# A change to a kernel

A Trainium2 kernel in raw Bass. Each change is traced through the code before it is run; then its result is given, and at the end why.

## The inputs

From the reference program:

~~~python
kernel_name = 'mk_adaln_d1_jaxref_r8_d071d9'
_drawn_inputs = setup_inputs
def setup_inputs(seed: int=0):
    np.random.seed(seed)
    _w = jnp.asarray
    def _L0_attn_setup():
        import jax, jax.numpy as jnp
        import numpy as np
        BLOCK_H = 32
        BLOCK_W = 32
        N_FEAT = 512
        K_FEAT = 512
        key = jax.random.key(seed)
        k1, k2, k3 = jax.random.split(key, 3)
        data = jax.random.normal(k1, (4, 128, K_FEAT), dtype=jnp.float32)
        weight = jax.random.normal(k2, (N_FEAT, K_FEAT), dtype=jnp.float32) * 0.02
        nb, kb = (N_FEAT // BLOCK_H, K_FEAT // BLOCK_W)
        block_pattern = jax.random.randint(k3, (nb, kb), 0, 2, dtype=jnp.int32)
        mask = jnp.repeat(jnp.repeat(block_pattern, BLOCK_H, axis=0), BLOCK_W, axis=1)
        return {'data': data, 'weight': weight, 'mask': mask}
    _L0_attn_in = _L0_attn_setup()
    def _L0_ffn_setup():
        import jax, jax.numpy as jnp
        import numpy as np
        HIDDEN = 512
        INTER = 1376
        SPARSITY = 0.5
        def _ternary_weight(key, out_dim, in_dim, sparsity):
            k_mask, k_sign = jax.random.split(key)
            nonzero = jax.random.bernoulli(k_mask, 1.0 - sparsity, (out_dim, in_dim))
            sign = jnp.where(jax.random.bernoulli(k_sign, 0.5, (out_dim, in_dim)), 1.0, -1.0)
            return (nonzero * sign).astype(jnp.float32)
        key = jax.random.key(seed)
        kx, kg, ku, kd, ksg, ksu, ksd = jax.random.split(key, 7)
        x = jax.random.normal(kx, (4, 256, HIDDEN), dtype=jnp.float32)
        Wg = _ternary_weight(kg, INTER, HIDDEN, SPARSITY)
        Wu = _ternary_weight(ku, INTER, HIDDEN, SPARSITY)
        Wd = _ternary_weight(kd, HIDDEN, INTER, SPARSITY)
        ag = jax.random.uniform(ksg, (INTER,), dtype=jnp.float32, minval=0.5, maxval=1.5) / np.sqrt(HIDDEN)
        au = jax.random.uniform(ksu, (INTER,), dtype=jnp.float32, minval=0.5, maxval=1.5) / np.sqrt(HIDDEN)
        ad = jax.random.uniform(ksd, (HIDDEN,), dtype=jnp.float32, minval=0.5, maxval=1.5) / np.sqrt(INTER)
        return {'x': x, 'Wg': Wg, 'Wu': Wu, 'Wd': Wd, 'ag': ag, 'au': au, 'ad': ad}
    _L0_ffn_in = _L0_ffn_setup()
    _L0_c = _w((lambda *s: np.random.randn(*s).astype(np.float32) * 0.05)(2, 512))
    _L0_wmod = _w((lambda *s: np.random.randn(*s).astype(np.float32) * 0.05)(512, 6 * 512) * 512 ** (-0.5))
    _d = {'L0_attn_data': _L0_attn_in['data'], 'L0_attn_weight': _L0_attn_in['weight'], 'L0_attn_mask': _L0_attn_in['mask'], 'L0_ffn_Wg': _L0_ffn_in['Wg'], 'L0_ffn_Wu': _L0_ffn_in['Wu'], 'L0_ffn_Wd': _L0_ffn_in['Wd'], 'L0_ffn_ag': _L0_ffn_in['ag'], 'L0_ffn_au': _L0_ffn_in['au'], 'L0_ffn_ad': _L0_ffn_in['ad'], 'L0_c': _L0_c, 'L0_wmod': _L0_wmod}
    _x0 = _d['L0_attn_data']
    _d['L0_attn_data'] = jax.random.normal(jax.random.fold_in(jax.random.key(seed), 1), (2, 512, 512), dtype=_x0.dtype)
    del _x0
    return _d
def setup_inputs(seed=0):
    import zlib
    import numpy as np
    out = dict(_drawn_inputs(seed))
    spreads = {}
    factors = {'L0_ffn_ag': 3.044, 'L0_ffn_au': 3.55, 'L0_ffn_ad': 3.581}
    for name, (base, spread) in spreads.items():
        noise = np.random.default_rng([zlib.crc32(name.encode()), seed]).standard_normal(out[name].shape)
        drawn = base * np.exp(spread * noise) if base else spread * noise
        out[name] = jnp.asarray(drawn.astype(out[name].dtype))
    for name, factor in factors.items():
        out[name] = (out[name] * factor).astype(out[name].dtype)
    return out
~~~

## The kernel

This version passes the check below.

~~~python
from contextlib import ExitStack
import concourse.bass as bass
from concourse import mybir
F32 = mybir.dt.float32
F32R = mybir.dt.float32r
I32 = mybir.dt.int32
U16 = mybir.dt.uint16
U8 = mybir.dt.uint8
ALU = mybir.AluOpType
ACT = mybir.ActivationFunctionType
AX_X = mybir.AxisListType.X
P = 128
D = 512
KT = D // P
NB = 2
TT = 4
SEQ = TT * P
F = 1376
C = -(-F // P)
FT = F - (C - 1) * P
BLK = 32
NBLK = D // BLK
EPS = 1e-5
GATE_MIN = 0.25
STEPS = NB * C
LAG = 2
CHECKS_AT = {0: 1, 1: 2, 2: 2, 3: 2, 4: 1}
GROUPS = [(0, 3), (3, 6), (6, C)]
GROUP_OF = [g for g, (a, b) in enumerate(GROUPS) for _ in range(a, b)]
def gu_bank(s, u):
    return (2 * s + u + 2) % 3
def adaln_block(nc, x, att_w, att_mask, cond, mod_ln1, mod_ln2, mod_gate, w_gu, w_gu_tail, w_down,
                scales, scales_tail, down_scale, out):
    with ExitStack() as ctx:
        def sb(name, shape, dt=F32):
            return ctx.enter_context(nc.sbuf_tensor(name, shape, dt))
        def sem(name):
            return ctx.enter_context(nc.semaphore(name))
        xt = sb("xt", [P, NB * TT, D])
        xn = sb("xn", [P, TT, D])
        ht = sb("ht", [P, NB, KT, 2, SEQ], F32R)
        hbuf = sb("hbuf", [P, 2, SEQ])
        awork = sb("awork", [P, KT, D])
        maskt = sb("maskt", [P, KT, D], I32)
        wsplit = sb("wsplit", [P, KT * 2, D], F32R)
        modw = sb("modw", [P, 3, KT, D])
        rows = sb("rows", [P, 3, D])
        wffn = sb("wffn", [P, C, 3 * D])
        whi_gu = sb("whi_gu", [P, 2, 2 * D], F32R)
        whi_d2 = sb("whi_d2", [P, D], F32R)
        gscr = sb("gscr", [P, D])
        junk = sb("junk", [P, 3 * D], U8)
        scal = sb("scal", [P, C, 2])
        adb = sb("adb", [P, D])
        condt = sb("condt", [P, KT, NB])
        sc = sb("sc", [P, KT, BLK])
        ident = sb("ident", [P, P])
        blkones = sb("blkones", [P, P])
        sel = sb("sel", [P, NB])
        selb = sb("selb", [P, NB, P])
        oneplus = sb("oneplus", [P, 8])
        onecol = sb("onecol", [P, 1])
        msum = sb("msum", [P, KT, NBLK])
        keep = sb("keep", [P, KT, NBLK])
        modc = sb("modc", [P, 2, KT, 4])
        bns = sb("bns", [P, 2 * NB, TT, 6])
        mv = sb("mv", [P, 2 * NB, TT, 2])
        veps = sb("veps", [P, 2 * NB, TT])
        rstd = sb("rstd", [P, 2 * NB, TT])
        mhalf = sb("mhalf", [P, TT])
        chk = sb("chk", [P, C])
        flagv = sb("flagv", [P, len(GROUPS)])
        flags = sb("flags", [1, len(GROUPS)], I32)
        gates = maskt[:, :, :].bitcast(F32)
        silu_g = awork[:, 0:2, :]
        inner = awork[:, 2:4, :]
        def raw_gu(c, u, k):
            return wffn[:, c, (u * KT + k) * P:(u * KT + k + 1) * P]
        def raw_d(c):
            return wffn[:, c, 2 * D:3 * D]
        def whi_d(s):
            return wsplit[:, 6 + s % 3, :] if s % 3 < 2 else whi_d2[:, :]
        bank = [ctx.enter_context(nc.psum_tensor(f"bank{i}", [P, D], F32)) for i in range(8)]
        d_cond = sem("d_cond")
        d_x = [sem(f"d_x{t}") for t in range(NB * TT)]
        d_ln1 = [sem(f"d_ln1_{k}") for k in range(KT)]
        d_att = [sem(f"d_att{k}") for k in range(KT)]
        d_ln2 = [sem(f"d_ln2_{k}") for k in range(2)]
        d_gate = [sem(f"d_gate{k}") for k in range(2)]
        d_ffn = [sem(f"d_ffn{c}") for c in range(C)]
        d_small = sem("d_small")
        d_out = sem("d_out")
        zeroed = sem("zeroed")
        tail_zero = sem("tail_zero")
        ident_z = sem("ident_z")
        ident_ok = sem("ident_ok")
        consts_ok = sem("consts_ok")
        sel_ok = sem("sel_ok")
        selb_ok = sem("selb_ok")
        silu_c = sem("silu_c")
        rows_done = sem("rows_done")
        rows_copied = sem("rows_copied")
        cols_done = sem("cols_done")
        modc_ok = sem("modc_ok")
        gate_done = sem("gate_done")
        gate_a = sem("gate_a")
        gate_s = sem("gate_s")
        gate_m = sem("gate_m")
        gate_ok = sem("gate_ok")
        msum_ok = sem("msum_ok")
        blk_done = sem("blk_done")
        keep_ok = sem("keep_ok")
        masked = sem("masked")
        w_hi = sem("w_hi")
        w_lo = sem("w_lo")
        bn_done = sem("bn_done")
        stats_ok = sem("stats_ok")
        veps_ok = sem("veps_ok")
        rstd_ok = sem("rstd_ok")
        xn_ok = sem("xn_ok")
        xt_done = sem("xt_done")
        h_ok = sem("h_ok")
        h_hi = sem("h_hi")
        h_lo = sem("h_lo")
        att_done = sem("att_done")
        att_read = sem("att_read")
        x1_ok = sem("x1_ok")
        checked = sem("checked")
        flagv_ok = sem("flagv_ok")
        flag_done = sem("flag_done")
        flag_ok = sem("flag_ok")
        wgu_hi = sem("wgu_hi")
        wd_hi = sem("wd_hi")
        gate_mm = sem("gate_mm")
        up_mm = sem("up_mm")
        silu_ok = sem("silu_ok")
        inner_ok = sem("inner_ok")
        in_hi = sem("in_hi")
        in_lo = sem("in_lo")
        down_mm = sem("down_mm")
        acc_mm = sem("acc_mm")
        acc_read = sem("acc_read")
        out_ok = sem("out_ok")
        def wait_down(eng, s):
            if s % C == C - 1:
                eng.wait_ge(acc_mm, TT * (s // C + 1))
            else:
                eng.wait_ge(down_mm, s - s // C + 1)
        block = ctx.enter_context(nc.Block())
        @block.sync
        def _(sp):
            sp.dma_start(condt[:, :, :], cond).then_inc(d_cond, 16)
            for t in range(TT):
                sp.dma_start(xt[:, t, :], x[t * P:(t + 1) * P, :]).then_inc(d_x[t], 16)
            def load_ln1(k):
                sp.dma_start(modw[:, k // 2, 2 * (k % 2):2 * (k % 2) + 2, :], mod_ln1[k])\
                  .then_inc(d_ln1[k], 16)
                sp.dma_start(awork[:, k, :], att_w[k * P:(k + 1) * P, :]).then_inc(d_att[k], 16)
                sp.dma_start(maskt[:, k, :], att_mask[k * P:(k + 1) * P, :]).then_inc(d_att[k], 16)
            for k in range(KT - 1):
                load_ln1(k)
            for t in range(TT, 2 * TT):
                sp.dma_start(xt[:, t, :], x[t * P:(t + 1) * P, :]).then_inc(d_x[t], 16)
            load_ln1(KT - 1)
            sp.dma_start(modw[:, 2, :, :], mod_gate[0]).then_inc(d_gate[0], 16)
            for h in range(2):
                sp.wait_ge(rows_done, 2 * h + 2)
                sp.dma_start(modw[:, h, :, :], mod_ln2[h]).then_inc(d_ln2[h], 16)
            for c in range(C):
                if c < C - 1:
                    sp.dma_start(wffn[:, c, 0:2 * D], w_gu[c]).then_inc(d_ffn[c], 16)
                    sp.dma_start(raw_d(c), w_down[c * P:(c + 1) * P, :]).then_inc(d_ffn[c], 16)
                else:
                    sp.wait_ge(tail_zero, 1)
                    sp.dma_start(wffn[:, c, 0:2 * D].rearrange("p (n i) -> p n i", i=P)[:, :, 0:FT],
                                 w_gu_tail).then_inc(d_ffn[c], 16)
                    sp.dma_start(wffn[0:FT, c, 2 * D:3 * D], w_down[c * P:F, :])\
                      .then_inc(d_ffn[c], 16)
                if c == 4:
                    sp.wait_ge(rows_done, KT + 1)
                    sp.dma_start(modw[:, 2, :, :], mod_gate[1]).then_inc(d_gate[1], 16)
            for n in range(NB * TT):
                sp.wait_ge(out_ok, n + 1)
                sp.dma_start(out[n * P:(n + 1) * P, :], xt[:, n, :]).then_inc(d_out, 16)
            sp.wait_ge(d_out, 16 * NB * TT)
        @block.gpsimd
        def _(pool):
            pool.memset(ident[:, :], 0.0).then_inc(ident_z, 1)
            pool.memset(mhalf[:, :], -0.5).then_inc(ident_z, 1)
            pool.wait_ge(ident_z, 2)
            pool.affine_select(out=ident[:, :], in_=ident[:, :], compare_op=ALU.not_equal, fill=1.0,
                               base=0, pattern=[[-1, P]], channel_multiplier=1).then_inc(ident_ok, 1)
            def inverse_deviation(q):
                pool.wait_ge(stats_ok, TT * (q + 1))
                pool.tensor_scalar(veps[:, q, :], mv[:, q, :, 1], EPS, None, ALU.add)\
                    .then_inc(veps_ok, 1)
                pool.wait_ge(veps_ok, q + 1)
                pool.tensor_tensor(rstd[:, q, :], veps[:, q, :], mhalf[:, :], ALU.pow)\
                    .then_inc(rstd_ok, 1)
            def mask_weights(k):
                pool.wait_ge(d_att[k], 32)
                pool.wait_ge(keep_ok, k + 1)
                w = awork[:, k, :].rearrange("p (b i) -> p b i", i=BLK)
                pool.tensor_tensor(w, w, keep[:, k, :].unsqueeze(2).to_broadcast([P, NBLK, BLK]),
                                   ALU.mult).then_inc(masked, 1)
                pool.wait_ge(masked, k + 1)
                pool.wait_ge(w_hi, k + 1)
                pool.tensor_tensor(wsplit[:, 2 * k + 1, :], awork[:, k, :],
                                   wsplit[:, 2 * k, :].bitcast(F32), ALU.subtract).then_inc(w_lo, 1)
            def add_to_x(b, t):
                n = b * TT + t
                pool.wait_ge(att_read, n + 1)
                pool.tensor_tensor(xt[:, n, :], xt[:, n, :], xn[:, t, :], ALU.add).then_inc(x1_ok, 1)
            inverse_deviation(0)
            for k in range(KT):
                mask_weights(k)
                if k == KT - 2:
                    inverse_deviation(1)
            for b in range(NB):
                for t in range(TT):
                    add_to_x(b, t)
                inverse_deviation(2 + b)
            for t in range(TT):
                pool.wait_ge(acc_read, t + 1)
                pool.tensor_tensor(xt[:, t, :], xt[:, t, :], xn[:, t, :], ALU.add)\
                    .then_inc(out_ok, 1)
        @block.scalar
        def _(act):
            act.dma_start(scal[:, 0:C - 1, :], scales).then_inc(d_small, 16)
            act.wait_ge(zeroed, 2)
            act.dma_start(scal[0:FT, C - 1, :], scales_tail).then_inc(d_small, 16)
            act.dma_start(adb[:, :], down_scale.to_broadcast([P, D])).then_inc(d_small, 16)
            act.wait_ge(d_cond, 16)
            act.wait_ge(zeroed, 3)
            act.activation(sc[:, :, 0:NB], condt[:, :, :], ACT.Silu).then_inc(silu_c, 1)
            ROWS_BANK = [6, 6, 6, 6, 6, 2, 2, 3]
            ROWS_SLOT = [0, 1, 0, 1, 2, 0, 1, 2]
            def copy_rows(n):
                w = D // 2 if n < KT else D
                act.wait_ge(rows_done, n + 1)
                if n in (2, 3):
                    act.wait_ge(cols_done, n - 1)
                elif n in (5, 6):
                    act.wait_ge(cols_done, KT)
                elif n == 7:
                    act.wait_ge(gate_done, 2)
                act.activation(rows[:, ROWS_SLOT[n], 0:w], bank[ROWS_BANK[n]][:, 0:w], ACT.Copy)\
                   .then_inc(rows_copied, 1)
            def modulate(n):
                q, k = divmod(n, KT)
                layer, b = divmod(q, NB)
                act.wait_ge(xt_done, n + 1)
                act.wait_ge(modc_ok, k + 1 if layer == 0 else KT + 1 + k // 2)
                if n >= 2:
                    act.wait_ge(h_lo, n - 1)
                src = bank[4 + n % 2] if q < 2 else bank[n % 2] if q == 2 else bank[3]
                act.activation(hbuf[:, n % 2, :], src[:, :], ACT.Identity,
                               bias=modc[:, layer, k, 2 + b:3 + b],
                               scale=modc[:, layer, k, b:b + 1]).then_inc(h_ok, 1)
            def round_att(k):
                act.wait_ge(masked, k + 1)
                act.activation(wsplit[:, 2 * k, :], awork[:, k, :], ACT.Copy).then_inc(w_hi, 1)
            def check_chunk(c):
                act.wait_ge(d_ffn[c], 32)
                if c == C - 1:
                    act.wait_ge(tail_zero, 1)
                if c:
                    act.wait_ge(checked, c)
                low = wffn[:, c, :].bitcast(U16).rearrange("p (n h) -> p n h", h=2)[:, :, 0]
                act.activation(junk[:, :], low, ACT.Copy, accum_out=chk[:, c:c + 1])\
                   .then_inc(checked, 1)
            def round_gu(s):
                act.wait_ge(d_ffn[s % C], 32)
                if s >= 2:
                    act.wait_ge(up_mm, s - 1)
                act.activation(whi_gu[:, s % 2, :], wffn[:, s % C, 0:2 * D], ACT.Copy)\
                   .then_inc(wgu_hi, 1)
            def round_d(s):
                if s >= 3:
                    wait_down(act, s - 3)
                act.activation(whi_d(s), raw_d(s % C), ACT.Copy).then_inc(wd_hi, 1)
            for k in range(KT):
                copy_rows(k)
                modulate(k)
                round_att(k)
            for n in range(4, 8):
                modulate(n)
                if n == 5:
                    copy_rows(4)
            check_at = iter(range(C))
            copy_rows(5)
            copy_rows(6)
            for _ in range(GROUPS[0][1]):
                check_chunk(next(check_at))
            round_gu(0)
            for n in range(8, 12):
                modulate(n)
            for s in range(STEPS):
                if s + 1 < STEPS:
                    round_gu(s + 1)
                act.wait_ge(gate_mm, s + 1)
                if s == 0:
                    act.wait_ge(d_small, 48)
                if s >= 2:
                    act.wait_ge(inner_ok, s - 1)
                act.activation(silu_g[:, s % 2, :], bank[gu_bank(s, 0)][:, :], ACT.Silu,
                               scale=scal[:, s % C, 0:1]).then_inc(silu_ok, 1)
                round_d(s)
                for _ in range(CHECKS_AT.get(s, 0)):
                    c = next(check_at, None)
                    if c is not None:
                        check_chunk(c)
                if s == 3:
                    copy_rows(7)
                if 6 <= s < 10:
                    modulate(6 + s)
        @block.vector
        def _(dve):
            dve.memset(blkones[:, :], 0.0).then_inc(zeroed, 1)
            dve.memset(scal[:, C - 1, :], 0.0).then_inc(zeroed, 1)
            dve.memset(sc[:, :, :], 0.0).then_inc(zeroed, 1)
            dve.memset(oneplus[:, :], 0.0).then_inc(zeroed, 1)
            dve.wait_ge(zeroed, 4)
            for g in range(P // BLK):
                s = slice(g * BLK, (g + 1) * BLK)
                dve.memset(blkones[s, s], 1.0).then_inc(consts_ok, 1)
            dve.memset(onecol[:, :], 1.0).then_inc(consts_ok, 1)
            ones = oneplus[:, :].rearrange("p (g v b) -> p g v b", g=2, v=2)[:, :, 0, :]
            dve.memset(ones, 1.0).then_inc(consts_ok, 1)
            dve.memset(wffn[:, C - 1, :], 0.0).then_inc(tail_zero, 1)
            dve.wait_ge(ident_ok, 1)
            dve.tensor_reduce(sel[:, :], ident[:, :].rearrange("p (j r) -> p r j", r=BLK)[:, 0:NB, :],
                              AX_X, ALU.add).then_inc(sel_ok, 1)
            dve.wait_ge(sel_ok, 1)
            for b in range(NB):
                dve.tensor_copy(selb[:, b, :], sel[:, b:b + 1].to_broadcast([P, P]))\
                   .then_inc(selb_ok, 1)
            def stats(q, t):
                n = q * TT + t
                if q < 2:
                    dve.wait_ge(d_x[n], 16)
                else:
                    dve.wait_ge(x1_ok, n - NB * TT + 1)
                dve.bn_stats(bns[:, q, t, :], xt[:, n % (NB * TT), :]).then_inc(bn_done, 1)
                dve.wait_ge(bn_done, n + 1)
                dve.bn_aggr(mv[:, q, t, :], bns[:, q, t, :]).then_inc(stats_ok, 1)
            def normalise(q):
                dve.wait_ge(rstd_ok, q + 1)
                dve.wait_ge(stats_ok, TT * (q + 1))
                if q:
                    dve.wait_ge(xt_done, TT * q)
                if q >= 2:
                    dve.wait_ge(x1_ok, TT * (q - 1))
                for t in range(TT):
                    dve.tensor_scalar(xn[:, t, :], xt[:, q % NB * TT + t, :], mv[:, q, t, 0:1],
                                      rstd[:, q, t:t + 1], ALU.subtract, ALU.mult).then_inc(xn_ok, 1)
            def sum_mask(k):
                dve.wait_ge(d_att[k], 32)
                dve.tensor_reduce(msum[:, k, :], maskt[:, k, :].rearrange("p (b i) -> p b i", i=BLK),
                                  AX_X, ALU.add).then_inc(msum_ok, 1)
            def keep_blocks(k):
                dve.wait_ge(blk_done, k + 1)
                dve.tensor_scalar(keep[:, k, :], bank[7][:, 0:NBLK], 0.0, None, ALU.is_gt)\
                   .then_inc(keep_ok, 1)
            def mod_columns(n):
                dve.wait_ge(cols_done, n + 1)
                dve.wait_ge(consts_ok, 6)
                if n < KT:
                    dve.tensor_tensor(modc[:, 0, n, :], bank[7][:, 0:4], oneplus[:, 0:4], ALU.add)\
                       .then_inc(modc_ok, 1)
                else:
                    k = 2 * (n - KT)
                    dve.tensor_tensor(modc[:, 1, k:k + 2, :],
                                      bank[3][:, 0:8].rearrange("p (k v) -> p k v", v=4),
                                      oneplus[:, :].rearrange("p (k v) -> p k v", v=4), ALU.add)\
                       .then_inc(modc_ok, 1)
            def split(n):
                q, k = divmod(n, KT)
                b = q % NB
                dve.wait_ge(h_ok, n + 1)
                if q >= 2:
                    dve.wait_ge(att_done, TT * (b + 1))
                dve.tensor_copy(ht[:, b, k, 0, :], hbuf[:, n % 2, :]).then_inc(h_hi, 1)
                dve.wait_ge(h_hi, n + 1)
                dve.tensor_tensor(ht[:, b, k, 1, :], hbuf[:, n % 2, :],
                                  ht[:, b, k, 0, :].bitcast(F32), ALU.subtract).then_inc(h_lo, 1)
            def guard_gate(n, src):
                dve.wait_ge(gate_done, n + 1)
                dve.wait_ge(msum_ok, KT)
                half_sign, gate = gscr[:, :], gates[:, n, :]
                if n:
                    dve.wait_ge(gate_m, n)
                dve.tensor_scalar(half_sign, src[:, :], 0.0, 0.5, ALU.is_ge, ALU.subtract)\
                   .then_inc(gate_s, 1)
                dve.wait_ge(gate_s, n + 1)
                dve.scalar_tensor_tensor(gate, half_sign, 2.0, src[:, :], ALU.mult, ALU.mult)\
                   .then_inc(gate_a, 1)
                dve.wait_ge(gate_a, n + 1)
                dve.scalar_tensor_tensor(gate, gate, GATE_MIN, half_sign, ALU.max, ALU.mult)\
                   .then_inc(gate_m, 1)
                dve.wait_ge(gate_m, n + 1)
                if n >= 2:
                    dve.wait_ge(d_small, 48)
                    dve.tensor_tensor(gates[:, n, :], gates[:, n, :], adb[:, :], ALU.mult)\
                       .then_inc(gate_ok, 1)
            def gate_linear(b, t):
                n = b * TT + t
                dve.wait_ge(att_done, n + 1)
                dve.wait_ge(gate_m, b + 1)
                dve.wait_ge(xt_done, TT * NB + TT * b)
                if b:
                    dve.wait_ge(x1_ok, TT)
                dve.scalar_tensor_tensor(xn[:, t, :], bank[4 * b + t][:, :], 2.0, gates[:, b, :],
                                         ALU.mult, ALU.mult).then_inc(att_read, 1)
            def flag_vector(g):
                a, z = GROUPS[g]
                dve.wait_ge(checked, z)
                dve.tensor_reduce(flagv[:, g:g + 1], chk[:, a:z], AX_X, ALU.max)\
                   .then_inc(flagv_ok, 1)
            def read_flag(g):
                dve.wait_ge(flag_done, g + 1)
                dve.tensor_scalar(flags[0:1, g:g + 1], bank[3][0:1, 0:1], 0.0, None, ALU.is_gt)\
                   .then_inc(flag_ok, 1)
            def ffn_inner(s):
                c = s % C
                if s == 0:
                    dve.wait_ge(d_small, 48)
                dve.wait_ge(up_mm, s + 1)
                dve.wait_ge(silu_ok, s + 1)
                if s >= 2:
                    dve.wait_ge(in_lo, s - 1)
                dve.scalar_tensor_tensor(inner[:, s % 2, :], bank[gu_bank(s, 1)][:, :],
                                         scal[:, c, 1:2], silu_g[:, s % 2, :],
                                         ALU.mult, ALU.mult).then_inc(inner_ok, 1)
                dve.wait_ge(inner_ok, s + 1)
                if s >= 3:
                    wait_down(dve, s - 3)
                hi, lo = wsplit[:, 2 * (s % 3), :], wsplit[:, 2 * (s % 3) + 1, :]
                dve.tensor_copy(hi, inner[:, s % 2, :]).then_inc(in_hi, 1)
                dve.wait_ge(in_hi, s + 1)
                dve.tensor_tensor(lo, inner[:, s % 2, :], hi.bitcast(F32), ALU.subtract)\
                   .then_inc(in_lo, 1)
            def gate_ffn(b, t):
                n = b * TT + t
                dve.wait_ge(acc_mm, n + 1)
                dve.wait_ge(gate_ok, b + 1)
                dve.wait_ge(xt_done, 4 * TT)
                if b:
                    dve.wait_ge(out_ok, TT)
                dve.scalar_tensor_tensor(xn[:, t, :], bank[4 + t][:, :], 2.0, gates[:, 2 + b, :],
                                         ALU.mult, ALU.mult).then_inc(acc_read, 1)
            for t in range(TT):
                stats(0, t)
            normalise(0)
            mod_columns(0)
            sum_mask(0)
            keep_blocks(0)
            for k in range(KT):
                split(k)
                if k + 1 < KT:
                    mod_columns(k + 1)
                    sum_mask(k + 1)
                    keep_blocks(k + 1)
                if k == 1:
                    for t in range(TT):
                        stats(1, t)
                if k == 2:
                    normalise(1)
            split(4)
            split(5)
            guard_gate(0, bank[6])
            gate_linear(0, 0)
            gate_linear(0, 1)
            gate_linear(0, 2)
            gate_linear(0, 3)
            split(6)
            stats(2, 0)
            stats(2, 1)
            split(7)
            stats(2, 2)
            stats(2, 3)
            mod_columns(4)
            mod_columns(5)
            normalise(2)
            guard_gate(1, bank[2])
            flag_vector(0)
            read_flag(0)
            for n in range(8, 12):
                split(n)
            for s in range(STEPS):
                if s == 0:
                    for t in range(TT):
                        gate_linear(1, t)
                if s == 2:
                    read_flag(1)
                if s == 5:
                    guard_gate(3, bank[3])
                    read_flag(2)
                ffn_inner(s)
                if s == 0:
                    stats(3, 0)
                    stats(3, 1)
                if s == 1:
                    stats(3, 2)
                    stats(3, 3)
                    flag_vector(1)
                if s == 2:
                    normalise(3)
                if s == 4:
                    guard_gate(2, bank[3])
                    flag_vector(2)
                if 6 <= s < 10:
                    split(6 + s)
                if s == C + LAG - 1:
                    for t in range(TT):
                        gate_ffn(0, t)
            for t in range(TT):
                n = TT + t
                gate_ffn(1, t)
                dve.wait_ge(acc_read, n + 1)
                dve.tensor_tensor(xt[:, n, :], xt[:, n, :], xn[:, t, :], ALU.add).then_inc(out_ok, 1)
        @block.tensor
        def _(pe):
            def mod_rows(n, w, src, dst):
                if n == 0:
                    pe.wait_ge(silu_c, 1)
                for j in range(KT):
                    last = pe.matmul(dst[32 * j:32 * (j + 1), 0:w], sc[:, j, :], src(j), start=True, stop=True)
                last.then_inc(rows_done, 1)
            def rows_ln1(k):
                pe.wait_ge(d_ln1[k], 16)
                if k:
                    pe.wait_ge(rows_copied, k)
                m = modw[:, k // 2, 2 * (k % 2):2 * (k % 2) + 2, :].rearrange("p a n -> p (a n)")
                mod_rows(k, D // 2, lambda j: m[:, j * (D // 2):(j + 1) * (D // 2)], bank[6])
            def columns(n, slot, ntile, dst):
                pe.wait_ge(sel_ok, 1)
                for i in range(ntile * 2):
                    last = pe.matmul(dst[:, NB * i:NB * (i + 1)], rows[:, slot, i * P:(i + 1) * P],
                                     sel[:, :], start=True, stop=True)
                last.then_inc(cols_done, 1)
            def columns_ln1(k):
                pe.wait_ge(rows_copied, k + 1)
                if k:
                    pe.wait_ge(keep_ok, k)
                columns(k, k % 2, 1, bank[7])
            def mask_blocks(k):
                pe.wait_ge(msum_ok, k + 1)
                pe.wait_ge(consts_ok, 6)
                pe.wait_ge(modc_ok, k + 1)
                pe.matmul(bank[7][:, 0:NBLK], blkones[:, :], msum[:, k, :], start=True, stop=True)\
                  .then_inc(blk_done, 1)
            def transposes(n):
                q, k = divmod(n, KT)
                dst = bank[4 + n % 2] if q < 2 else bank[n % 2] if q == 2 else bank[3]
                if k == 0:
                    pe.wait_ge(xn_ok, TT * (q + 1))
                if q == 2 and k < 2:
                    pe.wait_ge(att_read, k + 1)
                elif q == 3:
                    pe.wait_ge(h_ok, n)
                elif n >= 2:
                    pe.wait_ge(h_ok, n - 1)
                for t in range(TT):
                    last = pe.transpose(dst[:, t * P:(t + 1) * P], xn[:, t, k * P:(k + 1) * P],
                                        ident[:, :])
                last.then_inc(xt_done, 1)
            def linear(b, k, t):
                if t == 0:
                    pe.wait_ge(h_lo, TT * b + k + 1)
                    if b == 0:
                        pe.wait_ge(w_lo, k + 1)
                if b == 1 and k == 0:
                    if t < 2:
                        pe.wait_ge(h_ok, 7 + t)
                    elif t == 2:
                        pe.wait_ge(gate_a, 1)
                    else:
                        pe.wait_ge(keep_ok, KT)
                for part in range(2):
                    for wpart in range(2):
                        last = pe.matmul(bank[4 * b + t][:, :],
                                         ht[:, b, k, part, t * P:(t + 1) * P],
                                         wsplit[:, 2 * k + wpart, :],
                                         start=(k == 0 and part == 0 and wpart == 0),
                                         stop=(k == KT - 1 and part == 1 and wpart == 1))
                if k == KT - 1:
                    last.then_inc(att_done, 1)
            def gate_all(b, slot, dst):
                pe.wait_ge(selb_ok, NB)
                pe.matmul(dst[:, :], selb[:, b, :], rows[:, slot, :], start=True, stop=True)\
                  .then_inc(gate_done, 1)
            def flag_sum(g):
                pe.wait_ge(flagv_ok, g + 1)
                pe.matmul(bank[3][0:1, 0:1], flagv[:, g:g + 1], onecol[:, :], start=True, stop=True)\
                  .then_inc(flag_done, 1)
            general = []
            def load_flag(g):
                pe.wait_ge(flag_ok, g + 1)
                general.append(pe.value_load(flags[0:1, g:g + 1], min_val=0, max_val=1))
            def gate_up(s):
                b, c = divmod(s, C)
                pe.wait_ge(wgu_hi, s + 1)
                def products(u, k, native):
                    dst = bank[gu_bank(s, u)]
                    if c == 0 and u == 0:
                        pe.wait_ge(h_lo, TT * (2 + b) + k + 1)
                    w = whi_gu[:, s % 2, (u * KT + k) * P:(u * KT + k + 1) * P]
                    for part in range(2):
                        h = ht[:, b, k, part, :]
                        if native:
                            w, h = raw_gu(c, u, k), h.bitcast(F32)
                        last = pe.matmul(dst[:, :], w, h, start=(k == 0 and part == 0),
                                         stop=(k == KT - 1 and part == 1))
                    return last
                if s == 0:
                    pe.wait_ge(gate_a, 2)
                elif s == 1:
                    pe.wait_ge(h_ok, 12)
                else:
                    pe.wait_ge(inner_ok, s - 1)
                yes = general[GROUP_OF[c]]
                with pe.If(yes):
                    for k in range(KT):
                        last = products(0, k, True)
                    last.then_inc(gate_mm, 1)
                with pe.Else():
                    for k in range(KT):
                        last = products(0, k, False)
                    last.then_inc(gate_mm, 1)
                if s == 0:
                    pe.wait_ge(h_ok, 11)
                else:
                    pe.wait_ge(silu_ok, s)
                with pe.If(yes):
                    for k in range(KT):
                        last = products(1, k, True)
                    last.then_inc(up_mm, 1)
                with pe.Else():
                    for k in range(KT):
                        last = products(1, k, False)
                    last.then_inc(up_mm, 1)
            def down(s):
                b, c = divmod(s, C)
                pe.wait_ge(in_lo, s + 1)
                pe.wait_ge(wd_hi, s + 1)
                def products(t, native):
                    for part in range(2):
                        h = wsplit[:, 2 * (s % 3) + part, t * P:(t + 1) * P]
                        w = whi_d(s)
                        if native:
                            h, w = h.bitcast(F32), raw_d(c)
                        last = pe.matmul(bank[4 + t][:, :], h, w, start=(c == 0 and part == 0),
                                         stop=(c == C - 1 and part == 1))
                    if c == C - 1:
                        last.then_inc(acc_mm, 1)
                    elif t == TT - 1:
                        last.then_inc(down_mm, 1)
                if c == 0:
                    if b == 0:
                        pe.wait_ge(att_read, 2 * TT)
                    else:
                        pe.wait_ge(acc_read, TT)
                with pe.If(general[GROUP_OF[c]]):
                    for t in range(TT):
                        products(t, True)
                with pe.Else():
                    for t in range(TT):
                        products(t, False)
            rows_ln1(0)
            columns_ln1(0)
            mask_blocks(0)
            pe.wait_ge(ident_ok, 1)
            for n in range(3):
                transposes(n)
            for k in range(KT):
                linear(0, k, 0)
                if k == KT - 1:
                    transposes(4)
                    transposes(5)
                    pe.wait_ge(d_gate[0], 16)
                    pe.wait_ge(rows_copied, 4)
                    mod_rows(4, D, lambda j: modw[:, 2, j, :], bank[6])
                else:
                    rows_ln1(k + 1)
                linear(0, k, 1)
                if k == KT - 1:
                    transposes(6)
                else:
                    columns_ln1(k + 1)
                linear(0, k, 2)
                if k == KT - 1:
                    transposes(7)
                    pe.wait_ge(rows_copied, 5)
                    gate_all(0, 2, bank[6])
                else:
                    mask_blocks(k + 1)
                linear(0, k, 3)
                if k == 0:
                    transposes(3)
            for k in range(KT):
                for t in range(TT):
                    linear(1, k, t)
                    if (k, t) == (0, 3):
                        pe.wait_ge(d_ln2[0], 16)
                        pe.wait_ge(att_read, 3)
                        mod_rows(5, D, lambda j: modw[:, 0, j, :], bank[2])
                    if (k, t) == (1, 1):
                        pe.wait_ge(rows_copied, 6)
                        pe.wait_ge(att_read, 4)
                        columns(4, 0, 2, bank[3])
                        pe.wait_ge(d_ln2[1], 16)
                        mod_rows(6, D, lambda j: modw[:, 1, j, :], bank[2])
                    if (k, t) == (2, 0):
                        pe.wait_ge(rows_copied, 7)
                        pe.wait_ge(modc_ok, KT + 1)
                        columns(5, 1, 2, bank[3])
                        gate_all(1, 2, bank[2])
                    if (k, t) == (3, 0):
                        transposes(8)
                        transposes(9)
                    if (k, t) == (3, 2):
                        transposes(10)
            transposes(11)
            pe.wait_ge(modc_ok, KT + 2)
            flag_sum(0)
            load_flag(0)
            for s in range(STEPS + LAG):
                if s == GROUPS[1][0]:
                    load_flag(1)
                if s == GROUPS[2][0]:
                    load_flag(2)
                if s == 5:
                    pe.wait_ge(gate_a, 3)
                    gate_all(1, 2, bank[3])
                if s < STEPS:
                    gate_up(s)
                if s == 2:
                    flag_sum(1)
                if s == 5:
                    pe.wait_ge(gate_a, 4)
                    flag_sum(2)
                if s >= LAG:
                    down(s - LAG)
                if s == 3:
                    pe.wait_ge(d_gate[1], 16)
                    mod_rows(7, D, lambda j: modw[:, 2, j, :], bank[3])
                if s == 4:
                    pe.wait_ge(rows_copied, 8)
                    gate_all(0, 2, bank[3])
                if 6 <= s < 10:
                    transposes(6 + s)
def kernel(L0_attn_data, L0_attn_weight, L0_attn_mask, L0_ffn_Wg, L0_ffn_Wu, L0_ffn_Wd, L0_ffn_ag,
           L0_ffn_au, L0_ffn_ad, L0_c, L0_wmod):
    import numpy as np
    from concourse import bacc
    from concourse.bass_utils import run_bass_kernel_spmd
    def c_(a):
        return np.ascontiguousarray(a)
    x = np.asarray(L0_attn_data)
    shape = x.shape
    nf = C - 1
    wmod = np.asarray(L0_wmod).reshape(KT, P, 6, D)
    def ln_weights(scale, shift):
        w = wmod[:, :, [scale, shift], :].reshape(KT, P, 2, KT, P)
        return w.transpose(3, 1, 0, 2, 4)
    gu = np.stack([np.asarray(L0_ffn_Wg), np.asarray(L0_ffn_Wu)])
    gu_full = gu[:, :nf * P].reshape(2, nf, P, KT, P).transpose(1, 4, 0, 3, 2)
    gu_tail = gu[:, nf * P:].reshape(2, FT, KT, P).transpose(3, 0, 2, 1)
    sc = np.stack([np.asarray(L0_ffn_ag), np.asarray(L0_ffn_au)])
    ln2 = ln_weights(4, 3).reshape(2, 2, P, KT, 2 * P).transpose(0, 2, 3, 1, 4)
    arrays = {
        "x": c_(x.reshape(NB * SEQ, D)),
        "att_w": c_(np.asarray(L0_attn_weight).T),
        "att_mask": c_(np.asarray(L0_attn_mask).T),
        "cond": c_(np.asarray(L0_c).T.reshape(KT, P, NB).transpose(1, 0, 2)),
        "mod_ln1": c_(ln_weights(1, 0).reshape(KT, P, 2, D)),
        "mod_ln2": c_(ln2.reshape(2, P, KT, D)),
        "mod_gate": c_(wmod[:, :, [2, 5], :].transpose(2, 1, 0, 3)),
        "w_gu": c_(gu_full.reshape(nf, P, 2 * D)),
        "w_gu_tail": c_(gu_tail.reshape(P, 2 * KT, FT)),
        "w_down": c_(np.asarray(L0_ffn_Wd).T),
        "scales": c_(sc[:, :nf * P].reshape(2, nf, P).transpose(2, 1, 0)),
        "scales_tail": c_(sc[:, nf * P:].T),
        "down_scale": c_(np.asarray(L0_ffn_ad).reshape(1, D)),
    }
    nc = bacc.Bacc("TRN2", target_bir_lowering=False, num_devices=1)
    args = [nc.dram_tensor(f"in_{name}", a.shape, mybir.dt.from_np(a.dtype), kind="ExternalInput").ap()
            for name, a in arrays.items()]
    args.append(nc.dram_tensor("out_0", (NB * SEQ, D), F32, kind="ExternalOutput").ap())
    adaln_block(nc, *args)
    r = run_bass_kernel_spmd(nc, [{f"in_{name}": a for name, a in arrays.items()}], core_ids=[0])
    return r.results[0]["out_0"].reshape(shape)
~~~

## The check

Each version is built for the chip and then run in the instruction-level simulator with its race detector on. The run must end, and the outputs must be finite and agree with the reference within bounds. A version can fail by a data race, a semaphore race, a deadlock, NaN or inf, wrong values, a read of memory that it has not written, or a refusal by the build. The simulator fills memory that was never written with NaN and refuses most reads of bytes that still belong to an earlier tile. The race detector takes semaphore waits and drains, with what follows from them, as order. Queue order serves between TensorE's matmuls and transposes, except in the row-tile case below; on another engine it does not order a compute instruction's write after an earlier compute instruction's read, whatever the distance. It also counts as data races, when nothing orders them, two engines on one PSUM bank and 32-partition quadrant, reads included; two matmuls from different row tiles of one tiling mode into one bank and quadrant; and two Pool instructions in which different Q7 cores both read or both write the same 16 partitions, the cores being counted from each operand's start partition. A wait on an engine's compute instruction covers its earlier compute instructions. Most reads of SBUF or PSUM bytes last written under another tensor's name are refused, padding included.

## Change 1, to the kernel above

~~~diff
--- before.py
+++ after.py
@@ -85,6 +85,7 @@
         d_x = [sem(f"d_x{t}") for t in range(NB * TT)]
         d_ln1 = [sem(f"d_ln1_{k}") for k in range(KT)]
         d_att = [sem(f"d_att{k}") for k in range(KT)]
+        d_mask = [sem(f"d_mask{k}") for k in range(KT)]
         d_ln2 = [sem(f"d_ln2_{k}") for k in range(2)]
         d_gate = [sem(f"d_gate{k}") for k in range(2)]
         d_ffn = [sem(f"d_ffn{c}") for c in range(C)]
@@ -152,16 +153,20 @@
             sp.dma_start(condt[:, :, :], cond).then_inc(d_cond, 16)
             for t in range(TT):
                 sp.dma_start(xt[:, t, :], x[t * P:(t + 1) * P, :]).then_inc(d_x[t], 16)
-            def load_ln1(k):
+            def load_att(k):
+                sp.dma_start(maskt[:, k, :], att_mask[k * P:(k + 1) * P, :]).then_inc(d_mask[k], 16)
+                sp.dma_start(awork[:, k, :], att_w[k * P:(k + 1) * P, :]).then_inc(d_att[k], 16)
                 sp.dma_start(modw[:, k // 2, 2 * (k % 2):2 * (k % 2) + 2, :], mod_ln1[k])\
                   .then_inc(d_ln1[k], 16)
-                sp.dma_start(awork[:, k, :], att_w[k * P:(k + 1) * P, :]).then_inc(d_att[k], 16)
-                sp.dma_start(maskt[:, k, :], att_mask[k * P:(k + 1) * P, :]).then_inc(d_att[k], 16)
+            def load_x(t):
+                sp.dma_start(xt[:, t, :], x[t * P:(t + 1) * P, :]).then_inc(d_x[t], 16)
             for k in range(KT - 1):
-                load_ln1(k)
-            for t in range(TT, 2 * TT):
-                sp.dma_start(xt[:, t, :], x[t * P:(t + 1) * P, :]).then_inc(d_x[t], 16)
-            load_ln1(KT - 1)
+                load_att(k)
+            load_x(TT)
+            load_x(TT + 1)
+            load_att(KT - 1)
+            load_x(TT + 2)
+            load_x(TT + 3)
             sp.dma_start(modw[:, 2, :, :], mod_gate[0]).then_inc(d_gate[0], 16)
             for h in range(2):
                 sp.wait_ge(rows_done, 2 * h + 2)
@@ -198,7 +203,7 @@
                 pool.tensor_tensor(rstd[:, q, :], veps[:, q, :], mhalf[:, :], ALU.pow)\
                     .then_inc(rstd_ok, 1)
             def mask_weights(k):
-                pool.wait_ge(d_att[k], 32)
+                pool.wait_ge(d_att[k], 16)
                 pool.wait_ge(keep_ok, k + 1)
                 w = awork[:, k, :].rearrange("p (b i) -> p b i", i=BLK)
                 pool.tensor_tensor(w, w, keep[:, k, :].unsqueeze(2).to_broadcast([P, NBLK, BLK]),
@@ -229,7 +234,6 @@
             act.dma_start(scal[:, 0:C - 1, :], scales).then_inc(d_small, 16)
             act.wait_ge(zeroed, 2)
             act.dma_start(scal[0:FT, C - 1, :], scales_tail).then_inc(d_small, 16)
-            act.dma_start(adb[:, :], down_scale.to_broadcast([P, D])).then_inc(d_small, 16)
             act.wait_ge(d_cond, 16)
             act.wait_ge(zeroed, 3)
             act.activation(sc[:, :, 0:NB], condt[:, :, :], ACT.Silu).then_inc(silu_c, 1)
@@ -280,9 +284,10 @@
                     wait_down(act, s - 3)
                 act.activation(whi_d(s), raw_d(s % C), ACT.Copy).then_inc(wd_hi, 1)
             for k in range(KT):
+                round_att(k)
                 copy_rows(k)
                 modulate(k)
-                round_att(k)
+            act.dma_start(adb[:, :], down_scale.to_broadcast([P, D])).then_inc(d_small, 16)
             for n in range(4, 8):
                 modulate(n)
                 if n == 5:
@@ -355,7 +360,7 @@
                     dve.tensor_scalar(xn[:, t, :], xt[:, q % NB * TT + t, :], mv[:, q, t, 0:1],
                                       rstd[:, q, t:t + 1], ALU.subtract, ALU.mult).then_inc(xn_ok, 1)
             def sum_mask(k):
-                dve.wait_ge(d_att[k], 32)
+                dve.wait_ge(d_mask[k], 16)
                 dve.tensor_reduce(msum[:, k, :], maskt[:, k, :].rearrange("p (b i) -> p b i", i=BLK),
                                   AX_X, ALU.add).then_inc(msum_ok, 1)
             def keep_blocks(k):
@@ -451,21 +456,21 @@
                                          ALU.mult, ALU.mult).then_inc(acc_read, 1)
             for t in range(TT):
                 stats(0, t)
+            sum_mask(0)
+            keep_blocks(0)
             normalise(0)
             mod_columns(0)
-            sum_mask(0)
-            keep_blocks(0)
             for k in range(KT):
+                if k + 1 < KT:
+                    sum_mask(k + 1)
+                if k >= 1:
+                    stats(1, k - 1)
                 split(k)
                 if k + 1 < KT:
+                    keep_blocks(k + 1)
                     mod_columns(k + 1)
-                    sum_mask(k + 1)
-                    keep_blocks(k + 1)
-                if k == 1:
-                    for t in range(TT):
-                        stats(1, t)
-                if k == 2:
-                    normalise(1)
+            stats(1, 3)
+            normalise(1)
             split(4)
             split(5)
             guard_gate(0, bank[6])
@@ -541,13 +546,13 @@
                 last.then_inc(cols_done, 1)
             def columns_ln1(k):
                 pe.wait_ge(rows_copied, k + 1)
-                if k:
-                    pe.wait_ge(keep_ok, k)
+                pe.wait_ge(keep_ok, k + 1)
                 columns(k, k % 2, 1, bank[7])
             def mask_blocks(k):
                 pe.wait_ge(msum_ok, k + 1)
                 pe.wait_ge(consts_ok, 6)
-                pe.wait_ge(modc_ok, k + 1)
+                if k:
+                    pe.wait_ge(modc_ok, k)
                 pe.matmul(bank[7][:, 0:NBLK], blkones[:, :], msum[:, k, :], start=True, stop=True)\
                   .then_inc(blk_done, 1)
             def transposes(n):
@@ -576,7 +581,7 @@
                     elif t == 2:
                         pe.wait_ge(gate_a, 1)
                     else:
-                        pe.wait_ge(keep_ok, KT)
+                        pe.wait_ge(modc_ok, KT)
                 for part in range(2):
                     for wpart in range(2):
                         last = pe.matmul(bank[4 * b + t][:, :],
@@ -667,37 +672,40 @@
                 with pe.Else():
                     for t in range(TT):
                         products(t, False)
+            def gate_rows():
+                pe.wait_ge(d_gate[0], 16)
+                pe.wait_ge(rows_copied, KT)
+                mod_rows(4, D, lambda j: modw[:, 2, j, :], bank[6])
+            def first_gate():
+                pe.wait_ge(rows_copied, 5)
+                gate_all(0, 2, bank[6])
+            mask_blocks(0)
             rows_ln1(0)
             columns_ln1(0)
-            mask_blocks(0)
             pe.wait_ge(ident_ok, 1)
-            for n in range(3):
-                transposes(n)
+            transposes(0)
+            transposes(1)
+            mask_blocks(1)
+            transposes(2)
+            between = {
+                (0, 0): [lambda: rows_ln1(1)],
+                (0, 1): [lambda: columns_ln1(1)],
+                (0, 2): [lambda: mask_blocks(2)],
+                (0, 3): [lambda: transposes(3)],
+                (1, 0): [lambda: rows_ln1(2)],
+                (1, 1): [lambda: columns_ln1(2)],
+                (1, 2): [lambda: mask_blocks(3)],
+                (2, 0): [lambda: rows_ln1(3)],
+                (2, 1): [lambda: columns_ln1(3)],
+                (3, 0): [lambda: transposes(4), lambda: transposes(5), gate_rows],
+                (3, 1): [lambda: transposes(6)],
+                (3, 2): [lambda: transposes(7), first_gate],
+            }
             for k in range(KT):
-                linear(0, k, 0)
-                if k == KT - 1:
-                    transposes(4)
-                    transposes(5)
-                    pe.wait_ge(d_gate[0], 16)
-                    pe.wait_ge(rows_copied, 4)
-                    mod_rows(4, D, lambda j: modw[:, 2, j, :], bank[6])
-                else:
-                    rows_ln1(k + 1)
-                linear(0, k, 1)
-                if k == KT - 1:
-                    transposes(6)
-                else:
-                    columns_ln1(k + 1)
-                linear(0, k, 2)
-                if k == KT - 1:
-                    transposes(7)
-                    pe.wait_ge(rows_copied, 5)
-                    gate_all(0, 2, bank[6])
-                else:
-                    mask_blocks(k + 1)
-                linear(0, k, 3)
-                if k == 0:
-                    transposes(3)
+                for t in range(TT):
+                    linear(0, k, t)
+                    for more in between.get((k, t), []):
+                        more()
             for k in range(KT):
                 for t in range(TT):
                     linear(1, k, t)
~~~

### Trace

1. The hunks in order.
- New semaphores `d_mask[k]`.
- SP: `load_ln1` becomes `load_att` (mask to `d_mask`, weight to `d_att`, then `mod_ln1`), and the second half of `x` is loaded around `load_att(3)`.
- Pool: `mask_weights` waits `d_att[k]` 16 instead of 32.
- ACT: the `adb` DMA moves after the first loop, and `round_att(k)` moves ahead of `copy_rows(k)` and `modulate(k)`.
- DVE: `sum_mask` waits `d_mask[k]` 16. `sum_mask(0)`/`keep_blocks(0)` move before `normalise(0)`, `stats(1, t)` is spread over the splits, `keep_blocks` goes ahead of `mod_columns`, and `normalise(1)` follows the loop.
- PE: `columns_ln1` waits `keep_ok` k+1, `mask_blocks` waits `modc_ok` k, and `linear(1,0,3)` waits `modc_ok` 4.
- PE: `mask_blocks` runs one to two trips earlier, and the interleaving becomes the `between` table.

2. Loads. Is each counter met by one meaning only? `d_mask[k]` receives one DMA of 16 and is awaited at 16. `d_att[k]` now receives only the weight DMA and is awaited at 16. The Trainium skill's DMA page says the full 16 means all data has landed, so both waits are whole. Pool no longer waits for the mask, but `mask_weights` does not read `maskt`, and `keep_ok` follows `msum_ok`, which follows `d_mask`. `guard_gate` later overwrites `maskt` after `msum_ok` 4, and DVE itself waited on all four `d_mask`. Closed.

3. `adb`. Is 48 on `d_small` still reached before its readers? Three DMAs of 16 remain on ACT, the last after ACT's first loop. The readers wait 48: `ffn_inner(0)`, `guard_gate` with n >= 2, and the first Silu of `gate_up`. The DMA sits earlier on ACT than that Silu. The count is sound provided ACT leaves its first loop.

4. Bank 7. The new order per k is mask sum, `keep_blocks` read, columns, `mod_columns` read. `mask_blocks(1)` waits `modc_ok` 1, so the columns of k=0 have been read. `columns_ln1(1)` waits `keep_ok` 2, so the mask sum of k=1 has been read. `mask_blocks(3)` waits `modc_ok` 3 and `columns_ln1(3)` waits `keep_ok` 4. The last reader is now `mod_columns(3)`, and `linear(1,0,3)`, the next writer of bank 7, waits `modc_ok` 4. No bank conflict.

5. Other buffers touched by the reorder. `rows` slots: `copy_rows(2)` waits `cols_done` 1 and `copy_rows(3)` waits `cols_done` 2, so slots 0 and 1 are released by their column matmuls. Bank 6: `rows_ln1(k)` waits `rows_copied` k. `xn`: `normalise(1)` waits `xt_done` 4 before overwriting, and `transposes(3)` delivers that count. `wsplit[:, 2*k, :]` is written after `masked` k+1 and read by Pool after `w_hi` k+1. `mask_blocks(0)` has its `blkones` from `consts_ok` 6 and its `msum` from `msum_ok` 1. No unordered access is seen.

6. Progress, first trip. PE issues `mask_blocks(0)` after `msum_ok` 1. DVE reaches `sum_mask(0)` after `stats(0, 0..3)`, then `keep_blocks(0)`, giving `keep_ok` 1. Pool runs `inverse_deviation(0)` with `stats_ok` 4, then `mask_weights(0)`. It raises `masked` to 1 and waits `w_hi` 1. ACT has issued Silu and now meets `round_att(0)`, which gives `w_hi` 1; then `copy_rows(0)` (`rows_done` 1). PE `columns_ln1(0)` follows, DVE `mod_columns(0)` gives `modc_ok` 1, and `modulate(0)` gives `h_ok` 1. The first trip closes.

7. Trip k=1. DVE does `sum_mask(1)` and `split(0)` (`h_ok` 1), then `keep_blocks(1)`, which needs `blk_done` 2. PE issues `mask_blocks(1)` after `transposes(1)`, on `modc_ok` 1, and neither transpose of that stretch waits on `h_ok`. So `keep_ok` 2, `masked` 2, `w_hi` 2, `rows_copied` 2, `cols_done` 2, `modc_ok` 2 and `h_ok` 2 follow.

8. Trip k=2. DVE: `sum_mask(2)`, `stats(1, 0)` (`stats_ok` 5), `split(1)` on `h_ok` 2, and `keep_blocks(2)` on `blk_done` 3. PE's `mask_blocks(2)` sits after `linear(0,0,2)`, with `modc_ok` 2 and `msum_ok` 3. Pool does `mask_weights(2)`: `masked` 3, then `w_lo` 3 once ACT's `round_att(2)` raises `w_hi` to 3. ACT goes on with `copy_rows(2)` and `modulate(2)`, giving `h_ok` 3. DVE, after `mod_columns(2)`, does `sum_mask(3)`, `stats(1, 1)` (`stats_ok` 6), `split(2)` on `h_ok` 3, `keep_blocks(3)`, `mod_columns(3)`.

9. Pool between k=2 and k=3. The unchanged loop has `if k == KT - 2: inverse_deviation(1)`, with KT - 2 = 2. So before `mask_weights(3)` Pool executes `pool.wait_ge(stats_ok, TT * (q + 1))` with q=1, a wait for 8. In the old DVE order all four `stats(1, t)` came right after trip k=1. Does DVE now reach the eighth `bn_aggr` without help from `mask_weights(3)`?

10. The new DVE order at the end: trip k=3 does `stats(1, 2)` (`stats_ok` 4 + 3 = 7), then `split(3)`, and only after the loop `stats(1, 3)`, the eighth. `split(3)` executes `dve.wait_ge(h_ok, n + 1)`, a wait for 4. Only `modulate(3)` supplies the fourth `h_ok`. On ACT the new order is `round_att(3)`, `copy_rows(3)`, `modulate(3)`, and `round_att(3)` begins with `act.wait_ge(masked, 4)`. The fourth `masked` increment belongs to Pool's `mask_weights(3)`, which stands behind the wait for `stats_ok` 8.

11. Can anything break that ring? `stats_ok` is raised only by `bn_aggr` in `stats`, `h_ok` only by `modulate`, and `masked` only by `mask_weights`. Even if `mod_columns(3)` cannot complete, because `columns_ln1(3)` needs `rows_copied` 4 and `copy_rows(3)` is also behind `round_att(3)`, DVE merely stops one step sooner: `mod_columns(3)` waits `cols_done` 4, at the end of trip k=2. That corrects the reach in steps 8 and 10: DVE stops with `stats_ok` at 6, before `stats(1, 2)`. This is a shorter ring with the same Pool and ACT waits.

12. State at the stop. Pool waits `stats_ok` 8 with 6 present. ACT waits `masked` 4 with 3 present. DVE waits `cols_done` 4 with 3 present. PE waits in `columns_ln1(3)` for `rows_copied` 4 with 3 present, after `rows_ln1(3)` and `linear(0,2,1)`. SP later waits `out_ok`. No timing changes these counts, since each engine's program order fixes its waits.

13. Weighing. The DMA split, bank 7 ordering and `adb` move hold up in the accesses traced, and no data race was found ahead of the stop. The ring ACT `round_att(3)` → Pool `inverse_deviation(1)` → DVE `mod_columns(3)` → PE `columns_ln1(3)` → ACT `copy_rows(3)` is certain on every schedule. The old ACT order, with `round_att` last and the early `stats(1, t)`, did not form it. The forecast is a hang in the first attention phase, before any output is stored.

Verdict before the run: it deadlocks (chance of passing: 2 in 100).

### Result

The version deadlocked.

~~~text
DeadlockException: Deadlock detected!
simulate(): machine quiescent with 8 timeline(s) still parked — deadlock:
  Core 0: DVE waits for PE, PE waits for ACT, ACT waits for PL, PL waits for DVE.
  The program has branches, so an instruction said to be still to come may never run.
  Core 0: DVE is stuck at I-582 (EventSemaphore, just before kernel.py:374): cols_done (Sem148) is 3 and must be >= 4. PE I-1164 (Matmult, kernel.py:544) would add 1, but comes 2 instructions after I-1162, where PE is stuck; 2 more instructions would add to it.
  Core 0: PE is stuck at I-1162 (EventSemaphore, just before kernel.py:544): rows_copied (Sem147) is 3 and must be >= 4. ACT I-227 (Activation, kernel.py:251) would add 1, but comes 2 instructions after I-224, where ACT is stuck; 4 more instructions would add to it.
  Core 0: ACT is stuck at I-224 (Activation, kernel.py:266): masked (Sem158) is 3 and must be >= 4. PL I-156 (TensorTensor, kernel.py:209) would add 1, but comes 3 instructions after I-151, where PL is stuck.
  Core 0: PL is stuck at I-151 (TensorScalarPtr, kernel.py:200): stats_ok (Sem162) is 6 and must be >= 8. DVE I-587 (BNStatsAggregate, kernel.py:351) would add 1, but comes 3 instructions after I-582, where DVE is stuck; 9 more instructions would add to it.
  Core 0: SP is stuck at I-89 (DMACopy, kernel.py:186): rows_done (Sem146) is 4 and must be >= 5. PE I-1195 (Matmult, kernel.py:533) would add 1, but comes 29 instructions after I-1162, where PE is stuck; 3 more instructions would add to it.
~~~

## Trying a fix

Steps 9 to 12 found this ring: PL holds for `stats_ok` 8 with 6, so `masked` stays 3, `rows_copied` 3 and `cols_done` 3. The repair can free `mask_weights(3)` from that wait; moving `inverse_deviation(1)` behind it keeps the new DVE and ACT orders.

~~~diff
--- before.py
+++ after.py
@@ -220,5 +220,5 @@
             for k in range(KT):
                 mask_weights(k)
-                if k == KT - 2:
+                if k == KT - 1:
                     inverse_deviation(1)
             for b in range(NB):
~~~

`mask_weights(3)` needs only `d_att`, `keep_ok` 4 and `w_hi` 4, all reachable with `stats_ok` at 6. `masked` 4 then frees ACT, PE and DVE in turn, and `stats(1, 3)` supplies the eighth count before `normalise(1)` awaits `rstd_ok` 2. No count or buffer changes. The remaining risk is a race or a later stall in the reordered PE table that the early stop hid; the accesses traced show none. Chance of passing: 90 in 100.

The patched version passed the check.

The run confirms that change 1 passes with `inverse_deviation(1)` behind `mask_weights(3)`. The patch cures the ring but gives up computing batch 1's `rstd` ahead of `mask_weights(3)`. Issuing all four `stats(1, t)` before `mod_columns(3)` would likely serve too, untried. The forecast's "needs only" is false: `mask_weights(3)` also waits for its own `masked` 4. No hunk was tested alone, and the patched version was not run on a chip.

## Why change 1 failed

The deciding rule comes from the code: an engine issues in program order, so a wait holds back whatever stands behind it, here the increment that its own feeders need. In the passing kernel all four `stats(1, t)` ran at `k == 1`, before `mod_columns(3)`, so Pool's wait needed nothing from `mask_weights(3)`. A chip would hang too; the Trainium skill's page on debugging hangs lists an unsatisfiable set of semaphore waits as a cause.

The trace in hindsight. The forecast was right. Steps 9 to 11 decided it.

Step 10 is false in "`split(3)` executes" as the place DVE reaches, and in `stats_ok` "4 + 3 = 7"; step 11 corrects both: DVE stops in `mod_columns(3)` with 6. Step 8 lists `mod_columns(3)` as if passed; step 11 corrects that too. Step 11 is false in "a shorter ring": the ring through `split(3)` has three engines, DVE, ACT and Pool, while the one through `mod_columns(3)` adds PE and has four.

Step 1 is false in "one to two trips earlier": `mask_blocks(1)`, `mask_blocks(2)` and `mask_blocks(3)` each move one trip earlier, and `mask_blocks(0)` only moves ahead of `rows_ln1(0)`, before the loop. Nothing in the verdict rests on it.

Step 12 is false in "SP later waits `out_ok`": SP is stuck waiting for `rows_done` 5 with 4 present, at `sp.wait_ge(rows_done, KT + 1)`. SP is outside the ring.

The result settles the ring; the patched version supports the closures of steps 2 to 5 under the checker.

To carry over. When instructions are reordered on several engines, re-trace every wait, the unchanged ones on an engine whose order was kept included, here Pool's `stats_ok` 8 before `mask_weights(3)`, and check that its increments do not depend on what stands behind it.
